# A change to a kernel

A Trainium2 kernel in Tile for eight cores. Each change is traced through the code before it is run; then its result is given, and at the end why.

## The inputs

From the reference program:

~~~python
kernel_name = 'mk_macaron_d2_jaxref_r8_16af80'
~~~

The reference program's inputs, by name, type and shape, before any split over the cores:

~~~text
L0_attn_x: bfloat16 [4, 1024, 128]
L0_attn_Wqkv: bfloat16 [384, 128]
L0_attn_Wout: bfloat16 [128, 128]
L0_attn_bout: bfloat16 [128]
L0_ffn_router_w: bfloat16 [8, 128]
L0_ffn_expert_bias: bfloat16 [8]
L0_ffn_w1: bfloat16 [8, 256, 128]
L0_ffn_w3: bfloat16 [8, 256, 128]
L0_ffn_w2: bfloat16 [8, 128, 256]
L0_ffn_sw1: bfloat16 [2, 256, 128]
L0_ffn_sw3: bfloat16 [2, 256, 128]
L0_ffn_sw2: bfloat16 [2, 128, 256]
L1_attn_in_proj_weight: bfloat16 [3072, 128]
L1_attn_in_proj_bias: bfloat16 [3072]
L1_attn_out_proj_weight: bfloat16 [128, 1024]
L1_attn_out_proj_bias: bfloat16 [128]
L1_ffn_w_gate: bfloat16 [352, 128]
L1_ffn_w_up: bfloat16 [352, 128]
L1_ffn_w_down: bfloat16 [128, 352]
~~~

## The kernel

This version passes the check below.

~~~python
import numpy as np
import ml_dtypes
import concourse.bass as bass
from concourse import mybir
F32 = mybir.dt.float32
BF16 = mybir.dt.bfloat16
F16 = mybir.dt.float16
I32 = mybir.dt.int32
ACT = mybir.ActivationFunctionType
ALU = mybir.AluOpType
AX = mybir.AxisListType
GROUPS = [list(range(8))]
BIG = -1.0e30
STAGE = 99
def input_shard_spec():
    return {}
def kernel(tc, ins, outs):
    nc = tc.nc
    out = outs[0]
    V, S, G, T = nc.vector, nc.scalar, nc.gpsimd, nc.tensor
    bf = ml_dtypes.bfloat16
    ident = np.eye(128, dtype=np.float32)
    mk = np.full((8, 128, 128), BIG, np.float32)
    for r in range(8):
        for R in range(8):
            for ii in range(16):
                for qq in range(16):
                    if ii < qq or (ii == qq and R <= r):
                        mk[r, qq::32, R * 16 + ii] = 0.0
    eye16 = np.zeros((128, 4, 16), np.float32)
    for g in range(4):
        for q in range(16):
            eye16[32 * g + q, :, q] = 1.0
    neg = np.full((128, 128), BIG, np.float32)
    for t in range(128):
        for s in range(128):
            if t % 32 == s % 32:
                neg[t, s] = 0.0
    mneg = np.zeros((128, 2), np.float32)
    for p in range(128):
        c = (p % 32) // 8
        mneg[p, 0] = -1.0 if c % 2 else 0.0
        mneg[p, 1] = -1.0 if c >= 2 else 0.0
    rowsel = np.kron(np.eye(4, dtype=np.float32), np.ones((32, 1), np.float32))
    cb = np.concatenate([ident, neg, eye16.reshape(128, 64), np.tile(ident, (1, 4))], axis=1)
    cb_d = nc.inline_tensor(cb.astype(bf), name="cbf")
    cf = np.concatenate([ident, mneg, np.zeros((128, 2)), np.full((128, 4), -0.5, np.float32),
                         np.tile(-1e-6 * np.arange(8, dtype=np.float32), (128, 1)), np.ones((128, 128)), rowsel], axis=1)
    qmask = np.zeros((32, 8, 128), np.float32)
    for j in range(8):
        for q in range(128):
            if q < 16 * j:
                qmask[16, j, q] = 1.0
            elif q < 16 * j + 16:
                qmask[q - 16 * j, j, q] = 1.0
    qm_d = nc.inline_tensor(qmask.reshape(32, 1024).astype(bf), name="cqm")
    kre_d = nc.dram_tensor("kre_keep", [4, 128, 4096], BF16)
    cf_d = nc.inline_tensor(cf.astype(np.float32), name="cf32")
    mk_d = nc.inline_tensor(mk.astype(bf), name="cmask")
    import contextlib
    with contextlib.ExitStack() as ctx:
        P1 = ctx.enter_context(tc.sbuf_pool(name="one", bufs=1))
        PW = ctx.enter_context(tc.sbuf_pool(name="work", bufs=2))
        PG = ctx.enter_context(tc.sbuf_pool(name="gate", bufs=4))
        PS = ctx.enter_context(tc.psum_pool(name="ps", bufs=1))
        cnt = [0]
        def nm(s):
            cnt[0] += 1
            return f"{s}{cnt[0]}"
        def psA(dt=F32):
            return PS.tile([128, 1024], dt, name=nm("pa"), tag="a", bufs=2)
        def psB(dt=F32):
            return PS.tile([128, 512 if dt == F32 else 1024], dt, name=nm("pb"), tag="b", bufs=2)
        def psC():
            return PS.tile([128, 512], F32, name=nm("pc"), tag="c", bufs=2)
        SHARE = {"kall0": "w1n", "kall1": "w3n", "kall2": "w2n", "qT": "kall3", "kT5": "w1n", "v5": "w3n", "oT": "w2n", "every": "w1n", "of": "vmine0", "x5T": "k40"}
        def one(shape, dt, name):
            return P1.tile(shape, dt, name=name, tag=SHARE.get(name, name))
        pid = nc.sync.partition_id()
        x0 = one([128, 4, 128], BF16, "x0")
        nc.sync.dma_start(
            out=x0[:], in_=ins["L0_attn_x"][:, :, :].rearrange("b (i r) d -> i b r d", r=8)[:, :, bass.ds(pid, 1), :].rearrange("i b r d -> i b (r d)"))
        cbt = one([128, cb.shape[1]], BF16, "cbt")
        cft = one([128, cf.shape[1]], F32, "cft")
        nc.sync.dma_start(out=cbt[:], in_=cb_d[:, :])
        nc.sync.dma_start(out=cft[:], in_=cf_d[:, :])
        idb = cbt[:, 0:128]
        negm = cbt[:, 128:256]
        eye16t = cbt[:, 256:320]
        id4 = cbt[:, 320:832]
        idf = cft[:, 0:128]
        mnegk = cft[:, 128:129]
        mnegq = cft[:, 129:130]
        mhalf = cft[:, 132:136]
        tiebrk = cft[:, 136:144]
        idf_ones = cft[:, 144:145]
        rsel = cft[:, 272:276]
        w1n = one([128, 10, 2, 128], BF16, "w1n")
        w3n = one([128, 10, 2, 128], BF16, "w3n")
        w2n = one([128, 10, 256], BF16, "w2n")
        def ld(t, key, lo, n, pat):
            nc.sync.dma_start(out=t[:, lo:lo + n], in_=ins[key][:, :, :].rearrange(pat, **({"c": 2} if "c" in pat else {})))
        rwn = one([8, 128], BF16, "rwn")
        nc.sync.dma_start(out=rwn[:], in_=ins["L0_ffn_router_w"][:, :])
        ebb = one([128, 8], BF16, "ebb")
        nc.sync.dma_start(out=ebb[:], in_=ins["L0_ffn_expert_bias"][:].unsqueeze(0).broadcast_to([128, 8]))
        for e in range(0, 8, 2):
            nc.sync.dma_start(out=w1n[:, 2 + e:4 + e], in_=ins["L0_ffn_w1"][e:e + 2].rearrange("e (p c) d -> p e c d", c=2))
            nc.sync.dma_start(out=w3n[:, 2 + e:4 + e], in_=ins["L0_ffn_w3"][e:e + 2].rearrange("e (p c) d -> p e c d", c=2))
            nc.sync.dma_start(out=w2n[:, 2 + e:4 + e], in_=ins["L0_ffn_w2"][e:e + 2].rearrange("e d h -> d e h"))
        ld(w1n, "L0_ffn_sw1", 0, 2, "e (p c) d -> p e c d")
        ld(w3n, "L0_ffn_sw3", 0, 2, "e (p c) d -> p e c d")
        ld(w2n, "L0_ffn_sw2", 0, 2, "e d h -> d e h")
        wqkvn = one([128, 3, 128], BF16, "wqkvn")
        nc.sync.dma_start(out=wqkvn[:], in_=ins["L0_attn_Wqkv"][:, :].rearrange("(c p) d -> p c d", p=128))
        won = one([128, 128], BF16, "won")
        nc.sync.dma_start(out=won[:], in_=ins["L0_attn_Wout"][:, :])
        boutb = one([128, 128], BF16, "boutb")
        nc.sync.dma_start(out=boutb[:], in_=ins["L0_attn_bout"][:].unsqueeze(0).broadcast_to([128, 128]))
        mkt = one([128, 128], BF16, "mkt")
        nc.sync.dma_start(out=mkt[:], in_=mk_d[:, :, :][bass.ds(pid, 1), :, :].rearrange("r p k -> p (r k)"))
        wgn = one([128, 3, 128], BF16, "wgn")
        wun = one([128, 3, 128], BF16, "wun")
        for t, k in ((wgn, "L1_ffn_w_gate"), (wun, "L1_ffn_w_up")):
            nc.sync.dma_start(out=t[:, 0:2], in_=ins[k][0:256].rearrange("(c p) d -> p c d", p=128))
            nc.sync.dma_start(out=t[0:96, 2], in_=ins[k][256:352])
        wdn = one([128, 352], BF16, "wdn")
        nc.sync.dma_start(out=wdn[:], in_=ins["L1_ffn_w_down"][:, :])
        wpn = one([128, 24, 128], BF16, "wpn")
        nc.sync.dma_start(out=wpn[:], in_=ins["L1_attn_in_proj_weight"][:, :].rearrange("(c p) d -> p c d", p=128))
        wopn = one([128, 1024], BF16, "wopn")
        nc.sync.dma_start(out=wopn[:], in_=ins["L1_attn_out_proj_weight"][:, :])
        ipb = one([128, 24], BF16, "ipb")
        nc.sync.dma_start(out=ipb[:], in_=ins["L1_attn_in_proj_bias"][:].rearrange("(c p) -> p c", p=128), allow_slow_non_contiguous=True)
        opbb = one([128, 128], BF16, "opbb")
        nc.sync.dma_start(out=opbb[:], in_=ins["L1_attn_out_proj_bias"][:].unsqueeze(0).broadcast_to([128, 128]))
        flip = [0]
        def evac(dst, src):
            flip[0] ^= 1
            if flip[0]:
                V.tensor_copy(dst, src)
            else:
                S.copy(dst, src)
        def ln_b(x, dst, b):
            st = PW.tile([128, 6], F32, name=nm("st"), tag="st", bufs=4)
            mv = PW.tile([128, 2], F32, name=nm("mv"), tag="mv", bufs=4)
            rs = PW.tile([128, 1], F32, name=nm("rs"), tag="rs", bufs=4)
            V.bn_stats(st[:], x[:, b, :])
            V.bn_aggr(mv[:], st[:])
            G.tensor_scalar(mv[:, 1:2], mv[:, 1:2], 1e-5, None, ALU.add)
            G.tensor_tensor(rs[:], mv[:, 1:2], mhalf[:, 0:1], ALU.pow)
            V.tensor_scalar(dst, x[:, b, :], mv[:, 0:1], rs[:], ALU.subtract, ALU.mult)
            return rs
        def ln_t(x, b, preload=None):
            xn = PW.tile([128, 128], F32, name=nm("xn"), tag="xn", bufs=4)
            rs = ln_b(x, xn[:], b)
            if preload is not None:
                junk = PW.tile([128, 1], F32, name=nm("junk"), tag="junk")
                S.activation(junk[:], rs[:], preload, scale=0.0)
            pt = psB()
            T.transpose(pt[:, 0:128], xn[:], idf)
            return pt
        xA = one([128, 4, 128], F32, "xA")
        xB = one([128, 4, 128], F32, "xB")
        xC = one([128, 4, 128], F32, "xC")
        G.tensor_copy(xA[:], x0[:])
        w1T = one([128, 10, 2, 128], BF16, "w1T")
        w3T = one([128, 10, 2, 128], BF16, "w3T")
        w2T = one([128, 10, 2, 128], BF16, "w2T")
        def prep_expert(e):
            pt = psB(BF16)
            for c in range(2):
                T.transpose(pt[:, c * 128:(c + 1) * 128], w1n[:, e, c, :], idb)
                T.transpose(pt[:, 256 + c * 128:384 + c * 128], w3n[:, e, c, :], idb)
                T.transpose(pt[:, 512 + c * 128:640 + c * 128], w2n[:, e, c::2], idb)
            evac(w1T[:, e].rearrange("p a b -> p (a b)"), pt[:, 0:256])
            evac(w3T[:, e].rearrange("p a b -> p (a b)"), pt[:, 256:512])
            evac(w2T[:, e].rearrange("p a b -> p (a b)"), pt[:, 512:768])
        rT = one([128, 8], BF16, "rT")
        ebias = one([128, 8], F32, "ebias")
        lnst = {}
        def ln_1(x, b):
            st = PW.tile([128, 6], F32, name=nm("st"), tag="st", bufs=4)
            mv = PW.tile([128, 2], F32, name=nm("mv"), tag="mv", bufs=4)
            rs = PW.tile([128, 1], F32, name=nm("rs"), tag="rs", bufs=4)
            V.bn_stats(st[:], x[:, b, :])
            V.bn_aggr(mv[:], st[:])
            G.tensor_scalar(mv[:, 1:2], mv[:, 1:2], 1e-5, None, ALU.add)
            G.tensor_tensor(rs[:], mv[:, 1:2], mhalf[:, 0:1], ALU.pow)
            lnst[b] = (mv, rs)
        def ln_2(x, b, pool):
            mv, rs = lnst[b]
            xn = PW.tile([128, 128], F32, name=nm("xn"), tag="xn", bufs=4)
            V.tensor_scalar(xn[:], x[:, b, :], mv[:, 0:1], rs[:], ALU.subtract, ALU.mult)
            lnst[b] = xn
            if pool is not None:
                ln_t2(b, pool)
        def ln_t2(b, pool):
            xn = lnst[b]
            pt = lnst[b] = pool()
            T.transpose(pt[:, 0:128], xn[:], idf)
        def ln_3(xh, xl, b):
            pt = lnst[b]
            S.copy(xh, pt[:, 0:128])
            V.tensor_tensor(xl, pt[:, 0:128], xh, ALU.subtract)
        def xhl():
            xh = PW.tile([128, 512], BF16, name=nm("xh"), tag="xh", bufs=1)
            xl = PW.tile([128, 512], BF16, name=nm("xl"), tag="xl", bufs=1)
            return xh, xl
        def ffn0(x, xo, first, pre=None):
            xh, xl = pre or xhl()
            for b in range(0 if pre is None else 4, 4):
                bs = slice(b * 128, (b + 1) * 128)
                pt = ln_t(x0 if first else x, b)
                S.copy(xh[:, bs], pt[:, 0:128])
                V.tensor_tensor(xl[:, bs], pt[:, 0:128], xh[:, bs], ALU.subtract)
            yacc = PW.tile([128, 4, 128], F32, name=nm("yacc"), tag="yacc", bufs=1)
            G.tensor_copy(yacc[:], x[:])
            cw = PW.tile([128, 4, 8], F32, name=nm("cw"), tag="cw")
            def router():
                if first:
                    ptr = psB(BF16)
                    T.transpose(ptr[:, 0:8], rwn[:], idb[0:8, 0:8])
                    V.tensor_copy(rT[:], ptr[:, 0:8])
                    V.tensor_tensor(ebias[:], ebb[:], tiebrk, ALU.add)
                pl = psB()
                for b in range(4):
                    for k, xx in enumerate((xh, xl)):
                        T.matmul(pl[:, b * 8:(b + 1) * 8], lhsT=xx[:, b * 128:(b + 1) * 128], rhs=rT[:],
                                 start=(b == 0 and k == 0), stop=(k == 1), skip_group_check=True)
                lg = PW.tile([128, 4, 8], F32, name=nm("lg"), tag="lg")
                V.tensor_tensor(lg[:], pl[:, 0:32].rearrange("p (b e) -> p b e", e=8), ebias[:].unsqueeze(1).broadcast_to([128, 4, 8]), ALU.add)
                m8 = PW.tile([128, 4, 8], F32, name=nm("m8"), tag="m8")
                for b in range(4):
                    V.max(m8[:, b, :], lg[:, b, :])
                dd = PW.tile([128, 4], F32, name=nm("dd"), tag="dd")
                V.tensor_tensor(dd[:], m8[:, :, 0], m8[:, :, 1], ALU.subtract)
                th = PW.tile([128, 4], F32, name=nm("th"), tag="th")
                S.activation(th[:], dd[:], ACT.Tanh, scale=0.5)
                w2nd = PW.tile([128, 4], F32, name=nm("w2nd"), tag="w2nd")
                G.tensor_scalar(th[:], th[:], 0.5, None, ALU.mult)
                G.tensor_scalar(w2nd[:], th[:], -0.5, 0.25, ALU.mult, ALU.add)
                is1 = PW.tile([128, 4, 8], F32, name=nm("is1"), tag="is1")
                V.tensor_tensor(is1[:], lg[:], m8[:, :, 0:1].broadcast_to([128, 4, 8]), ALU.is_ge)
                V.tensor_tensor(cw[:], lg[:], m8[:, :, 1:2].broadcast_to([128, 4, 8]), ALU.is_ge)
                G.tensor_tensor(cw[:], cw[:], w2nd[:].unsqueeze(2).broadcast_to([128, 4, 8]), ALU.mult)
                G.tensor_tensor(is1[:], is1[:], th[:].unsqueeze(2).broadcast_to([128, 4, 8]), ALU.mult)
                G.tensor_tensor(cw[:], cw[:], is1[:], ALU.add)
            pend = []
            state = {}
            def flush():
                e, c, gh, gl, bl = pend.pop(0)
                st0 = e != 1 and c == 0
                if st0:
                    state["acc"] = psC()
                acc = state["acc"]
                for k, gg in enumerate((gh, gl)):
                    for n, b in enumerate(bl):
                        T.matmul(acc[:, n * 128:(n + 1) * 128], lhsT=gg[:, n * 128:(n + 1) * 128], rhs=w2T[:, e, c, :],
                                 start=(st0 and k == 0 and n == 0), stop=(e != 0 and c == 1 and k == 1), skip_group_check=True)
                if c == 1 and e != 0:
                    for n, b in enumerate(bl):
                        an = acc[:, n * 128:(n + 1) * 128]
                        if e == 1:
                            V.scalar_tensor_tensor(xo[:, b], an, 0.5, yacc[:, b], ALU.mult, ALU.add)
                        else:
                            V.scalar_tensor_tensor(yacc[:, b], an, cw[:, b, e - 2:e - 1], yacc[:, b], ALU.mult, ALU.add)
            chunks = [(e, c, (0, 1, 2, 3)) for e in range(2, 10) for c in range(2)]
            chunks += [(e, c, bl) for bl in ((0, 1), (2, 3)) for e in range(2) for c in range(2)]
            for idx, (e, c, bl) in enumerate(chunks):
                if first and c == 0 and bl[0] == 0:
                    prep_expert(e)
                if pre is not None and idx in (2, 5, 8):
                    fp4_quant((2, 5, 8).index(idx))
                if pre is not None and idx in (13, 15, 17):
                    fp4_tr((13, 15, 17).index(idx))
                n = 128 * len(bl)
                cs = slice(bl[0] * 128, bl[0] * 128 + n)
                if idx % 3 == 2 and not first:
                    h1, h3 = psB()[:, 0:n], psB()[:, 0:n]
                else:
                    ph = psA()
                    h1, h3 = ph[:, 0:n], ph[:, 512:512 + n]
                for hh, wt in ((h1, w1T), (h3, w3T)):
                    T.matmul(hh, lhsT=wt[:, e, c, :], rhs=xh[:, cs], start=True, stop=False)
                    T.matmul(hh, lhsT=wt[:, e, c, :], rhs=xl[:, cs], start=False, stop=True)
                sl = PG.tile([128, n], F32, name=nm("sl"), tag="sl", bufs=4)
                S.activation(sl[:], h1, ACT.Silu)
                gt = PG.tile([128, n], F32, name=nm("gt"), tag="gt", bufs=3)
                V.tensor_tensor(gt[:], sl[:], h3, ALU.mult)
                gh = PG.tile([128, n], BF16, name=nm("gh"), tag="gh")
                S.copy(gh[:], gt[:])
                gl = PG.tile([128, n], BF16, name=nm("gl"), tag="gl")
                (V if e < 2 else G).tensor_tensor(gl[:], gt[:], gh[:], ALU.subtract)
                if idx == 1:
                    router()
                pend.append((e, c, gh, gl, bl))
                if len(pend) > 2:
                    flush()
            while pend:
                flush()
        def quant(src, dst, F, parts=128, meng=V, meng2=V):
            nb = F // 16
            b3 = lambda a: a.rearrange("p (n k) -> p n k", k=16)
            mx = PW.tile([128, 22], F32, name=nm("mx"), tag="mx", bufs=4)
            sc = PW.tile([128, 22], F32, name=nm("sc"), tag="sc", bufs=4)
            iv = PW.tile([128, 22], F32, name=nm("iv"), tag="iv", bufs=4)
            n = PW.tile([128, 352], F32, name=nm("qn"), tag="qn", bufs=3)
            m = PW.tile([128, 352], F32, name=nm("qm"), tag="qm", bufs=3)
            pp = slice(0, parts)
            V.tensor_reduce(mx[pp, 0:nb], b3(src), AX.X, ALU.max, apply_absolute_value=True)
            V.tensor_scalar(sc[pp, 0:nb], mx[pp, 0:nb], float(np.float32((1 + 2.0 ** -22) / 6.0)), 1e-12, ALU.mult, ALU.max)
            V.reciprocal(iv[pp, 0:nb], sc[pp, 0:nb])
            V.tensor_tensor(b3(n[pp, 0:F]), b3(src), iv[pp, 0:nb].unsqueeze(2).broadcast_to([parts, nb, 16]), ALU.mult)
            V.tensor_scalar(m[pp, 0:F].bitcast(I32), n[pp, 0:F].bitcast(I32), 0x7F800000, None, ALU.bitwise_and)
            meng.tensor_scalar(m[pp, 0:F], m[pp, 0:F], 1.0, 1.5 * 2.0 ** 22, ALU.max, ALU.mult)
            meng2.tensor_tensor(n[pp, 0:F], n[pp, 0:F], m[pp, 0:F], ALU.add)
            V.tensor_tensor(n[pp, 0:F], n[pp, 0:F], m[pp, 0:F], ALU.subtract)
            meng.tensor_tensor(b3(dst), b3(n[pp, 0:F]), sc[pp, 0:nb].unsqueeze(2).broadcast_to([parts, nb, 16]), ALU.mult)
        wqkvT = one([128, 3, 128], BF16, "wqkvT")
        wx4 = one([128, 2, 4, 128], BF16, "wx4")
        woT = one([128, 128], BF16, "woT")
        vmine = [one([128, 274], BF16, f"vmine{b}") for b in range(4)]
        k4 = [one([128, 4, 128], BF16, f"k4{b}") for b in range(4)]
        q4 = [one([128, 4, 128], BF16, f"q4{b}") for b in range(4)]
        zer = one([128, 128], BF16, "zer")
        def prep_attn():
            for b in range(4):
                G.memset(vmine[b][:], 1.0)
            G.memset(zer[:], 0.0)
            pt = psB(BF16)
            for c in range(3):
                T.transpose(pt[:, c * 128:(c + 1) * 128], wqkvn[:, c, :], idb)
            T.transpose(pt[:, 384:512], won[:], idb)
            V.tensor_copy(wqkvT[:].rearrange("p a b -> p (a b)"), pt[:, 0:384])
            V.tensor_copy(woT[:], pt[:, 384:512])
            for w in range(2):
                for s in range(4):
                    G.tensor_copy(wx4[:, w, s, :].rearrange("p (t c d) -> p t c d", t=4, c=4),
                                  wqkvT[:, w, s * 32:(s + 1) * 32].rearrange("p (t d) -> p t d", t=4).unsqueeze(2).broadcast_to([128, 4, 4, 8]))
        wgT = one([128, 352], F32, "wgT")
        wuT = one([128, 352], F32, "wuT")
        wdT = one([128, 3, 128], F32, "wdT")
        CH = [(0, 128), (128, 128), (256, 96)]
        wpT = one([128, 24, 128], BF16, "wpT")
        wopT = one([128, 8, 128], BF16, "wopT")
        obiasb = one([128, 128], F32, "obiasb")
        cap1 = one([128, 128], BF16, "cap1")
        idh = one([128, 128], F16, "idh")
        qb = one([128, 8], F32, "qb")
        wqs = {}
        def fp4_quant(i):
            wq = wqs[i] = PW.tile([128, 3, 128], F32, name=nm("wq"), tag=f"wq{i}", bufs=1)
            if i < 2:
                t = (wgn, wun)[i]
                quant(t[:, 0:2].rearrange("p a b -> p (a b)"), wq[:, 0:2].rearrange("p a b -> p (a b)"), 256)
                quant(t[0:96, 2], wq[0:96, 2], 128, 96)
            else:
                quant(wdn[:], wq[:].rearrange("p a b -> p (a b)")[:, 0:352], 352)
        def fp4_tr(i):
            wq = wqs[i]
            pt = psB()
            if i < 2:
                for c, (o, n) in enumerate(CH):
                    T.transpose(pt[:, o:o + n], wq[0:n, c, :], idf[0:n, 0:n])
                S.copy((wgT, wuT)[i][:], pt[:, 0:352])
            else:
                for c, (o, n) in enumerate(CH):
                    T.transpose(pt[0:n, c * 128:(c + 1) * 128], wq[:].rearrange("p a b -> p (a b)")[:, o:o + n], idf)
                    S.copy(wdT[0:n, c], pt[0:n, c * 128:(c + 1) * 128])
        def prep_l1():
            for c in range(0, 24, 8):
                pt = psB(BF16)
                for k in range(8):
                    T.transpose(pt[:, k * 128:(k + 1) * 128], wpn[:, c + k, :], idb)
                evac(wpT[:, c:c + 8].rearrange("p a b -> p (a b)"), pt[:])
            pt = psB(BF16)
            for k in range(8):
                T.transpose(pt[:, k * 128:(k + 1) * 128], wopn[:, k * 128:(k + 1) * 128], idb)
            evac(wopT[:].rearrange("p a b -> p (a b)"), pt[:])
            bvb = PW.tile([128, 8, 128], BF16, name=nm("bvb"), tag="kre", bufs=2)
            G.tensor_copy(bvb[:], ipb[:, 16:24].unsqueeze(2).broadcast_to([128, 8, 128]))
            pb = psB()
            for c in range(8):
                T.matmul(pb[:, 0:128], lhsT=bvb[:, c, :], rhs=wopT[:, c, :], start=(c == 0), stop=(c == 7))
            V.tensor_tensor(obiasb[:], opbb[:], pb[:, 0:128], ALU.add)
            G.tensor_scalar(cap1[:], negm, 80.0, -30000.0, ALU.add, ALU.max)
            G.tensor_copy(idh[:], idb)
            V.tensor_copy(qb[:], ipb[:, 0:8])
        ffn0(xA, xB, True)
        prep_attn()
        kall = [one([128, 8, 4, 128], BF16, f"kall{b}") for b in range(4)]
        vall = [one([128, 8, 274], BF16, f"vall{b}") for b in range(4)]
        vh = [v[:, :, 0:272].rearrange("p j (h c) -> p j h c", c=17) for v in vall]
        qmaxs = one([128, 4], F32, "qmaxs")
        scal = one([128, 4], F32, "scal")
        def proj4(pq, which, dst, mg, xh, xl):
            for s in range(4):
                T.matmul(pq[:, s * 128:(s + 1) * 128], lhsT=wx4[:, which, s, :], rhs=xh[:], start=(s == 0), stop=False, skip_group_check=True)
                T.matmul(pq[:, s * 128:(s + 1) * 128], lhsT=wx4[:, which, s, :], rhs=xl[:], start=False, stop=True, skip_group_check=True)
            hi = PG.tile([128, 512], BF16, name=nm("hi"), tag="gh")
            S.copy(hi[:], pq)
            V.scalar_tensor_tensor(dst[:].rearrange("p s i -> p (s i)"), hi[:], mg, pq, ALU.mult, ALU.add)
        qx, qpsum, qn2, qpn, incs = {}, {}, {}, {}, {}
        def qkv_a(b):
            xh = PW.tile([128, 128], BF16, name=nm("xhb"), tag="xhb", bufs=4)
            xl = PW.tile([128, 128], BF16, name=nm("xlb"), tag="xlb", bufs=4)
            ln_3(xh[:], xl[:], b)
            qx[b] = (xh, xl)
        def qkv_b(cc, b):
            xh, xl = qx[b]
            pq = qpsum[b] = psA()
            proj4(pq[:, 0:512], 1, k4[b], mnegk, xh, xl)
            i1 = cc.remote_dma_broadcast_einops(kall[b][:].rearrange("p r s i -> p r (s i)"), k4[b][:].rearrange("p s i -> p (s i)"),
                                                remote_sem=cc.sems[2 * b], repeat="R p f -> S p R f")
            incs[2 * b] = i1
        def qkv_v(cc, b):
            xh, xl = qx[b]
            pv = psB()
            wf = wqkvT[:].rearrange("p a b -> p (a b)")
            T.matmul(pv[:, 0:384], lhsT=xh[:], rhs=wf, start=True, stop=False)
            T.matmul(pv[:, 0:384], lhsT=xl[:], rhs=wf, start=False, stop=True)
            vm = vmine[b][:, 0:272].rearrange("p (h c) -> p h c", c=17)
            pvv = pv[:, 256:384].rearrange("p (h d) -> p h d", d=8)
            sq = PG.tile([128, 256], F32, name=nm("sq"), tag="gl")
            S.activation(sq[:], pv[:, 0:256], ACT.Square)
            S.copy(vm[:, :, 0:8], pvv)
            nr = PW.tile([128, 32], F32, name=nm("nr"), tag="nr")
            V.tensor_reduce(nr[:], sq[:].rearrange("p (n d) -> p n d", d=8), AX.X, ALU.add)
            V.tensor_reduce(vmine[b][:, 272:273], nr[:, 16:32], AX.X, ALU.max)
            V.tensor_tensor(vm[:, :, 8:16], pvv, vm[:, :, 0:8], ALU.subtract)
            i2 = cc.remote_dma_broadcast_einops(vall[b][:], vmine[b][:],
                                                remote_sem=cc.sems[2 * b + 1], repeat="R (j i) f -> S (R i) j f", sizes={"i": 16})
            incs[2 * b + 1] = i2
            qn = qn2[b] = PW.tile([128, 1], F32, name=nm("qn2"), tag="qn2")
            V.tensor_reduce(qn[:], nr[:, 0:16], AX.X, ALU.max)
        def qkv_c(b):
            proj4(qpsum[b][:, 512:1024], 0, q4[b], mnegq, *qx[b])
        def qkv_d(b):
            pn = qpn[b] = psB()
            T.matmul(pn[0:1, 0:128], lhsT=qn2[b][:], rhs=idf, start=True, stop=True, skip_group_check=True)
            qm = qn2[b] = PW.tile([1, 1], F32, name=nm("qmx"), tag="qmx")
            V.tensor_reduce(qm[:], pn[0:1, 0:128], AX.X, ALU.max)
            V.tensor_scalar(qm[:], qm[:], 1e-10, None, ALU.max)
        def qkv_e(b):
            T.matmul(qpn[b][:, 300:301], lhsT=cft[0:1, 144:272], rhs=qn2[b][:], start=True, stop=True, skip_group_check=True)
            V.tensor_copy(qmaxs[:, b:b + 1], qpn[b][:, 300:301])
        UNITS = [(0,), (1, 7), (2, 6), (3, 5), (4,)]
        dall = one([128, 132], F32, "dall")
        SC0 = float(np.float32(8 ** -0.5))
        def tail_a(b):
            ot, st = ots_[b], tst[b]
            tr = PW.tile([128, 4, 4, 32], F32, name=nm("tr"), tag="ots")
            V.transpose(tr[:].rearrange("p t b c -> p (t b c)"), ot[:])
            st["tr"] = tr
        def tail_b(b):
            st = tst[b]
            tr = st["tr"]
            rr = dall[:, b * 16:(b + 1) * 16].rearrange("p (t b) -> p t b", t=4)
            V.reciprocal(rr, tr[:, :, :, 16])
            on = PW.tile([128, 4, 4, 8], F32, name=nm("on"), tag="on")
            onv = on[:].rearrange("p b t d -> p t b d")
            V.tensor_tensor(onv, tr[:, :, :, 0:8], tr[:, :, :, 8:16], ALU.add)
            V.tensor_tensor(onv, onv, rr.unsqueeze(3).broadcast_to([128, 4, 4, 8]), ALU.mult)
            oT0 = PW.tile([128, 128], F32, name=nm("oT0"), tag="oT0", bufs=1)
            V.transpose(oT0[:], on[:].rearrange("p b t d -> p (b t d)"))
            oh = st["oh"] = PW.tile([128, 128], BF16, name=nm("oh"), tag="oh")
            ol = st["ol"] = PW.tile([128, 128], BF16, name=nm("ol"), tag="ol")
            V.tensor_copy(oh[:], oT0[:])
            V.tensor_tensor(ol[:], oT0[:], oh[:], ALU.subtract)
        def tail_d(b):
            st = tst[b]
            pw = psB()
            T.matmul(pw[:, 0:128], lhsT=st["oh"][:], rhs=woT[:], start=True, stop=False)
            T.matmul(pw[:, 0:128], lhsT=st["ol"][:], rhs=woT[:], start=False, stop=True)
            V.tensor_tensor(xA[:, b, :], xB[:, b, :], pw[:, 0:128], ALU.add)
        def s_part(b, u, half, kre):
            sp = psA()
            for qd in range(2):
                t = half * 2 + qd
                col = qd * 512
                tl = slice(32 * t, 32 * t + 32)
                for ji, j in enumerate(u):
                    w = 128 - 16 * j
                    for s in range(4):
                        T.matmul(sp[:, col + s * w:col + (s + 1) * w], lhsT=kre[tl, s, j].rearrange("p r i -> p (r i)"),
                                 rhs=q4[b][tl, s, 16 * j:128], start=(s == 0 and ji == 0), stop=False, skip_group_check=True)
                    o = sp[:, col:col + 4 * w].rearrange("p (a w) -> p a w", a=4)
                    T.matmul(o[:, :, 0:16], lhsT=mkt[32 * t:32 * t + 16, :], rhs=eye16t[32 * t:32 * t + 16, :].rearrange("p (a w) -> p a w", a=4),
                             start=False, stop=True, skip_group_check=True)
                    col += 4 * w
            return sp
        def e_part(b, u, half, sp, eng):
            wtot = sum(128 - 16 * j for j in u)
            pe = PG.tile([128, 2, 512], F32, name=nm("pe"), tag="pe", bufs=4)
            S.activation(pe[:, :, 0:4 * wtot], sp[:].rearrange("p (q c) -> p q c", q=2)[:, :, 0:4 * wtot], ACT.Exp, scale=scal[:, b:b + 1])
            ph = pe[:].rearrange("p q c -> p (q c)").bitcast(BF16)[:, 1::2].rearrange("p (q c) -> p q c", q=2)
            pl = PG.tile([128, 2, 512], BF16, name=nm("pl"), tag="sl", bufs=4)
            eng.tensor_tensor(pl[:, :, 0:4 * wtot], pe[:, :, 0:4 * wtot], ph[:, :, 0:4 * wtot], ALU.subtract)
            return ph, pl
        def pv_part(b, ot, u, half, pp):
            for qd in range(2):
                t = half * 2 + qd
                col = 0
                for j in u:
                    w = 128 - 16 * j
                    for s in range(4):
                        T.matmul(ot[32 * s:32 * s + 17, t * 128 + 16 * j:(t + 1) * 128],
                                 lhsT=vh[b][:, j, 4 * s + t, :], rhs=pp[:, qd, col + s * w:col + (s + 1) * w],
                                 start=False, stop=False, skip_group_check=True)
                    col += 4 * w
        steps = [(b, ui, half) for b in range(4) for ui in range(5) for half in range(2)]
        LOLAG = 3
        kres, ots_, tst = {}, {}, {b: {} for b in range(4)}
        P = {}
        def prep_scale(b):
            km = PW.tile([128, 1], F32, name=nm("km"), tag="km")
            V.tensor_reduce(km[:], vall[b][:, :, 272], AX.X, ALU.max)
            V.scalar_tensor_tensor(km[:], km[:], 1e-10, qmaxs[:, b:b + 1], ALU.max, ALU.mult)
            V.reciprocal(km[:], km[:])
            V.tensor_scalar(scal[:, b:b + 1], km[:], float(51200.0 * 8 ** -0.5), SC0, ALU.mult, ALU.min)
            G.tensor_scalar(dall[:, 128 + b:129 + b], scal[:, b:b + 1], SC0, None, ALU.is_ge)
        def prep_kre(b, ss=(0, 1, 2, 3)):
            if ss[0] == 0:
                kres[b] = PW.tile([128, 4, 8, 8, 16], BF16, name=nm("kre"), tag="kre")
            kre = kres[b]
            for s in ss:
                src = kall[b][:, :, s, :].rearrange("p r (j i) -> p j r i", i=16)
                (G if s == 1 else V).tensor_copy(kre[:, s], src)
            if ss[-1] == 3:
                nc.sync.dma_start(out=kre_d[b, :, :], in_=kre[:].rearrange("p s j r i -> p (s j r i)"))
        ones_t = []
        def onesb():
            return ones_t[-1][:]
        def row_max1(g, hf, qT, kT5):
            gs = slice(g * 128, (g + 1) * 128)
            sp = psA()
            for par in range(2):
                for cc4 in range(4):
                    c = hf * 4 + cc4
                    T.matmul(sp[:, par * 512 + cc4 * 128:par * 512 + (cc4 + 1) * 128],
                             lhsT=qT[64 * par:64 * par + 64, c, gs], rhs=kT5[64 * par:64 * par + 64, c, gs],
                             start=(cc4 == 0), stop=True, skip_group_check=True)
            for par in range(2):
                T.matmul(sp[:, par * 512:(par + 1) * 512], lhsT=negm, rhs=id4, start=False, stop=True, skip_group_check=True)
            mx = PW.tile([128, 8], F32, name=nm("smx"), tag="rr")
            V.tensor_reduce(mx[:], sp[:].rearrange("p (h k) -> p h k", k=128), AX.X, ALU.max)
            V.tensor_scalar(mx[:], mx[:], -1.0, None, ALU.mult)
            dg = PW.tile([128, 2, 4, 128], BF16, name=nm("dg"), tag="ots")
            for h in range(8):
                V.tensor_scalar(dg[:, h // 4, h % 4, :], idb, mx[:, h:h + 1], None, ALU.mult)
            return dg
        def split_diag(mx):
            f = PW.tile([128, 128], F32, name=nm("dgf"), tag="xn", bufs=4)
            hi = PW.tile([128, 128], BF16, name=nm("dgh"), tag="xlb", bufs=4)
            lo = PW.tile([128, 128], BF16, name=nm("dgl"), tag="xlb", bufs=4)
            V.tensor_scalar(f[:], idf, mx[:], None, ALU.mult)
            V.tensor_copy(hi[:], f[:])
            V.tensor_tensor(lo[:], f[:], hi[:], ALU.subtract)
            return hi, lo
        def attn0_safe():
            qmt = PW.tile([32, 8, 128], BF16, name=nm("qmt"), tag="ots")
            nc.sync.dma_start(out=qmt[:].rearrange("p j q -> p (j q)"), in_=qm_d[:, :])
            kmt = PW.tile([32, 128], BF16, name=nm("kmt"), tag="kmt", bufs=1)
            G.memset(kmt[:], BIG)
            V.tensor_copy(kmt[0:16], mkt[0:16, :])
            for b in range(4):
                kre = PW.tile([128, 4, 8, 8, 16], BF16, name=nm("kre"), tag="kre")
                nc.sync.dma_start(out=kre[:].rearrange("p s j r i -> p (s j r i)"), in_=kre_d[b, :, :])
                ot = psC()
                T.matmul(ot[:], lhsT=zer[:], rhs=id4, start=True, stop=False, skip_group_check=True)
                for s in range(4):
                    for t in range(4):
                        qz = PW.tile([128, 128], BF16, name=nm("qzs"), tag="xhb", bufs=4)
                        V.tensor_scalar(qz[:], q4[b][:, s, :], rsel[:, t:t + 1], None, ALU.mult)
                        sp = psA()
                        for hb in range(2):
                            T.matmul(sp[:, hb * 512:(hb + 1) * 512], lhsT=qz[:], rhs=kre[:, s, 4 * hb:4 * hb + 4].rearrange("p j r i -> p (j r i)"),
                                     start=True, stop=False, skip_group_check=True)
                        for j in range(8):
                            T.matmul(sp[:, j * 128:(j + 1) * 128], lhsT=qmt[:, j, :], rhs=kmt[:], start=False, stop=True, skip_group_check=True)
                        mx = PW.tile([128, 1], F32, name=nm("smx"), tag="rr")
                        V.tensor_reduce(mx[:], sp[:], AX.X, ALU.max)
                        V.tensor_scalar(mx[:], mx[:], -1.0, None, ALU.mult)
                        dgs = split_diag(mx)
                        sq = psA()
                        offs = {}
                        for j in range(8):
                            w = 128 - 16 * j
                            offs[j] = (j // 4) * 512 + sum(128 - 16 * jj for jj in range(4 * (j // 4), j))
                            o = sq[:, offs[j]:offs[j] + w]
                            T.matmul(o, lhsT=kre[:, s, j].rearrange("p r i -> p (r i)"), rhs=qz[:, 16 * j:128], start=(j % 4 == 0), stop=False, skip_group_check=True)
                            T.matmul(o[:, 0:16], lhsT=mkt[0:16, :], rhs=eye16t[0:16, 0:16], start=False, stop=False, skip_group_check=True)
                            for dg in dgs:
                                T.matmul(o, lhsT=onesb(), rhs=dg[:, 16 * j:128], start=False, stop=True, skip_group_check=True)
                        pe = PG.tile([128, 2, 512], F32, name=nm("pe"), tag="pe", bufs=4)
                        pl = PG.tile([128, 2, 512], BF16, name=nm("pl"), tag="sl", bufs=4)
                        ph = pe[:].rearrange("p q c -> p (q c)").bitcast(BF16)[:, 1::2].rearrange("p (q c) -> p q c", q=2)
                        for hb, n in ((0, 416), (1, 160)):
                            S.activation(pe[:, hb, 0:n], sq[:, hb * 512:hb * 512 + n], ACT.Exp, scale=float(8 ** -0.5))
                            V.tensor_tensor(pl[:, hb, 0:n], pe[:, hb, 0:n], ph[:, hb, 0:n], ALU.subtract)
                        for pp in (ph, pl):
                            for j in range(8):
                                w = 128 - 16 * j
                                o = offs[j] % 512
                                T.matmul(ot[32 * s:32 * s + 17, t * 128 + 16 * j:(t + 1) * 128], lhsT=vh[b][:, j, 4 * s + t, :],
                                         rhs=pp[:, j // 4, o:o + w], start=False, stop=False, skip_group_check=True)
                ots_[b] = ot
                tail_a(b)
                tail_b(b)
                tail_d(b)
        def good_rows():
            cl = PW.tile([128, 132], F32, name=nm("cl"), tag="cl", bufs=1)
            G.tensor_scalar(cl[:], dall[:], 1e-25, 1e25, ALU.max, ALU.min)
            ok = PW.tile([128, 132], F32, name=nm("ok"), tag="ok", bufs=1)
            V.tensor_tensor(ok[:], cl[:], dall[:], ALU.is_equal)
            oks = PW.tile([128, 1], F32, name=nm("oks"), tag="oks")
            V.tensor_reduce(oks[:], ok[:], AX.X, ALU.add)
            pn = psB()
            T.matmul(pn[0:1, 0:1], lhsT=oks[:], rhs=idf_ones, start=True, stop=True)
            oki = PW.tile([1, 1], I32, name=nm("oki"), tag="oki")
            V.tensor_copy(oki[:], pn[0:1, 0:1])
            return nc.values_load(oki[0:1, 0:1], min_val=0, max_val=16896)
        def with_ones():
            o = PW.tile([128, 128], BF16, name=nm("ones"), tag="onesb", bufs=1)
            G.memset(o[:], 1.0)
            ones_t.append(o)
        def attn0(cc):
            ET = mybir.EngineType
            pre = xhl()
            ev = {}
            def at(k, fn, *a):
                ev.setdefault(k, []).append((fn, a))
            def got(b):
                cc.wait_inc(cc.sems[2 * b], incs[2 * b], acquire=[kall[b][:]])
                cc.wait_inc(cc.sems[2 * b + 1], incs[2 * b + 1], acquire=[vall[b][:]])
            def addb():
                G.tensor_tensor(xB[:], xB[:], boutb[:].unsqueeze(1).broadcast_to([128, 4, 128]), ALU.add)
            at(1, qkv_d, 1)
            at(4, qkv_e, 1)
            at(3, addb)
            for b, k in ((2, 1), (3, 5)):
                at(k, qkv_b, cc, b)
                at(k + 1, qkv_v, cc, b)
                at(k + 1, qkv_c, b)
                at(k + 2, got, b)
                at(k + 3, qkv_d, b)
                at(k + 7, qkv_e, b)
            for b in range(4):
                if b:
                    for i in range(3):
                        at(10 * b - 8 + i, prep_kre, b, ((0, 1), (2,), (3,))[i])
                    at(10 * b - 5, prep_scale, b)
                z = 10 * b + 9 + LOLAG
                at(z + 2, tail_a, b)
                at(z + 3, tail_b, b)
                at(z + 6, tail_d, b)
                at(z + 7, ln_1, xA, b)
                at(z + 9, ln_2, xA, b, None)
                at(z + 11, ln_t2, b, psB)
                at(z + 12, lambda b: ln_3(pre[0][:, b * 128:(b + 1) * 128], pre[1][:, b * 128:(b + 1) * 128], b), b)
            with tc.manual_schedule(engines={ET.PE, ET.Activation, ET.DVE, ET.Pool}):
                ln_1(xB, 0)
                ln_1(xB, 1)
                junk = PW.tile([128, 1], F32, name=nm("junk"), tag="junk")
                S.activation(junk[:], lnst[0][1][:], ACT.Exp, scale=0.0)
                ln_2(xB, 0, psC)
                ln_1(xB, 2)
                ln_2(xB, 1, psC)
                ln_1(xB, 3)
                qkv_a(0)
                qkv_b(cc, 0)
                qkv_a(1)
                ln_2(xB, 2, psC)
                ln_2(xB, 3, psC)
                qkv_v(cc, 0)
                qkv_b(cc, 1)
                qkv_v(cc, 1)
                qkv_a(2)
                qkv_a(3)
                qkv_c(0)
                qkv_d(0)
                qkv_c(1)
                qkv_e(0)
                got(0)
                got(1)
                prep_kre(0)
                prep_scale(0)
                for k in range(len(steps) + LOLAG + 14):
                    if k < len(steps):
                        b, ui, half = steps[k]
                        sp = s_part(b, UNITS[ui], half, kres[b])
                        P[k] = e_part(b, UNITS[ui], half, sp, G if (ui, half) in ((0, 1), (2, 0), (3, 1)) else V)
                        if (ui, half) == (0, 0):
                            ot = ots_[b] = psC()
                            T.matmul(ot[:], lhsT=zer[:], rhs=id4, start=True, stop=False, skip_group_check=True)
                    for fn, a in ev.get(k, []):
                        fn(*a)
                    if 0 <= k - 1 < len(steps):
                        b, ui, half = steps[k - 1]
                        pv_part(b, ots_[b], UNITS[ui], half, P[k - 1][0])
                    kl = k - LOLAG
                    if 0 <= kl < len(steps):
                        b, ui, half = steps[kl]
                        pv_part(b, ots_[b], UNITS[ui], half, P[kl][1])
                    if k == len(steps):
                        junk = PW.tile([128, 1], F32, name=nm("junk"), tag="junk")
                        S.activation(junk[:], mhalf[:, 0:1], ACT.Silu)
            return pre
        def ffn1(x, xo):
            xqTs = []
            for b in range(4):
                xn = PW.tile([128, 128], F32, name=nm("xn"), tag="xn", bufs=4)
                ln_b(x, xn[:], b)
                xq = PW.tile([128, 128], F32, name=nm("xq"), tag="xq", bufs=2)
                quant(xn[:], xq[:], 128, meng=V if b == 0 else G)
                pt = psB()
                T.transpose(pt[:, 0:128], xq[:], idf)
                xqT = PW.tile([128, 128], F32, name=nm("xqT"), tag="xqT", bufs=4)
                S.copy(xqT[:], pt[:, 0:128])
                xqTs.append(xqT)
            for b in range(4):
                ph = psA()
                T.matmul(ph[:, 0:352], lhsT=xqTs[b][:], rhs=wgT[:], start=True, stop=True)
                T.matmul(ph[:, 512:864], lhsT=xqTs[b][:], rhs=wuT[:], start=True, stop=True)
                sl = PG.tile([128, 352], F32, name=nm("s1"), tag="sl", bufs=4)
                S.activation(sl[:], ph[:, 0:352], ACT.Silu)
                h = PG.tile([128, 352], F32, name=nm("h"), tag="gt", bufs=3)
                V.tensor_tensor(h[:], sl[:], ph[:, 512:864], ALU.mult)
                hq = PG.tile([128, 352], F32, name=nm("hq"), tag="pe", bufs=4)
                quant(h[:], hq[:], 352, meng=G if b < 3 else V, meng2=G if b < 2 else V)
                pt = psB()
                hT = PW.tile([128, 3, 128], F32, name=nm("hT"), tag="hT")
                for c, (o, n) in enumerate(CH):
                    T.transpose(pt[0:n, c * 128:(c + 1) * 128], hq[:, o:o + n], idf)
                S.copy(hT[:, 0:2].rearrange("p a b -> p (a b)"), pt[:, 0:256])
                S.copy(hT[0:96, 2], pt[0:96, 256:384])
                acc = psC()
                for c, (o, n) in enumerate(CH):
                    T.matmul(acc[:, 0:128], lhsT=hT[0:n, c, :], rhs=wdT[0:n, c, :], start=(c == 0), stop=(c == 2))
                V.scalar_tensor_tensor(xo[:, b], acc[:, 0:128], 0.5, x[:, b], ALU.mult, ALU.add)
        x5T = one([128, 4, 4, 32], F16, "x5T")
        qT = one([128, 8, 512], F16, "qT")
        kT5 = one([128, 8, 512], F16, "kT5")
        v5 = one([128, 4, 16, 65], F16, "v5")
        oT = one([128, 8, 4, 128], F16, "oT")
        def l1_attention(safe):
            for s in range(4):
                pt = ln_t(xA, s, ACT.Exp if s == 3 else None)
                S.copy(x5T[:, :, s, :], pt[:, 0:128].rearrange("p (g q) -> p g q", g=4))
            G.tensor_tensor(xC[:], xA[:], obiasb[:].unsqueeze(1).broadcast_to([128, 4, 128]), ALU.add)
            x5f = x5T[:].rearrange("p g s q -> p (g s q)")
            G.memset(v5[:, :, :, 64:65], 1.0)
            for c in range(8):
                pq = psA()
                T.matmul(pq[:, 0:512], lhsT=wpT[:, c, :], rhs=x5f, start=True, stop=True)
                T.matmul(pq[:, 512:1024], lhsT=wpT[:, 8 + c, :], rhs=x5f, start=True, stop=True)
                V.tensor_scalar(qT[:, c, :], pq[:, 0:512], qb[:, c:c + 1], 0.125, ALU.add, ALU.mult)
                S.copy(kT5[:, c, :], pq[:, 512:1024])
            for g in range(4):
                pv = psA()
                for k in range(2):
                    T.matmul(pv[:, k * 512:(k + 1) * 512], lhsT=x5f[:, g * 128:(g + 1) * 128],
                             rhs=wpT[:, 16 + 4 * k:20 + 4 * k].rearrange("p a b -> p (a b)"), start=True, stop=True)
                V.tensor_copy(v5[:, g, 0:8, 0:64], pv[:, 0:512].rearrange("p (h d) -> p h d", d=64))
                S.copy(v5[:, g, 8:16, 0:64], pv[:, 512:1024].rearrange("p (h d) -> p h d", d=64))
            for g in range(4):
                gs = slice(g * 128, (g + 1) * 128)
                pes = []
                for hf in range(2):
                    dg = row_max1(g, hf, qT, kT5) if safe else None
                    sp = psA()
                    for cc4 in range(4):
                        c = hf * 4 + cc4
                        for par in range(2):
                            T.matmul(sp[:, par * 512 + cc4 * 128:par * 512 + (cc4 + 1) * 128],
                                     lhsT=kT5[64 * par:64 * par + 64, c, gs], rhs=qT[64 * par:64 * par + 64, c, gs],
                                     start=(cc4 == 0), stop=True, skip_group_check=True)
                    if safe:
                        for par in range(2):
                            T.matmul(sp[:, par * 512:(par + 1) * 512], lhsT=negm, rhs=id4, start=False, stop=False, skip_group_check=True)
                            T.matmul(sp[:, par * 512:(par + 1) * 512], lhsT=onesb(), rhs=dg[:, par].rearrange("p c q -> p (c q)"), start=False, stop=True, skip_group_check=True)
                    sm = PG.tile([128, 8, 128], F32, name=nm("sm"), tag="pe", bufs=4)
                    V.scalar_tensor_tensor(sm[:], sp[:].rearrange("p (h q) -> p h q", q=128), -80.0, cap1[:].unsqueeze(1).broadcast_to([128, 8, 128]), ALU.max, ALU.min)
                    pe = PG.tile([128, 2, 4, 128], BF16, name=nm("pe"), tag="sl", bufs=4)
                    S.activation(pe[:].rearrange("p a b c -> p (a b c)"), sm[:].rearrange("p h q -> p (h q)"), ACT.Exp)
                    pes.append(pe)
                rr = dall[:, 64 + g * 16:80 + g * 16]
                on = PW.tile([128, 16, 64], F16, name=nm("on5"), tag="ots")
                for h0, hn, pool in ((0, 7, psC), (7, 7, psC), (14, 2, psB)):
                    po = pool()
                    for k in range(hn):
                        hh = h0 + k
                        T.matmul(po[:, k * 65:(k + 1) * 65], lhsT=pes[hh // 8][:, hh % 2, (hh // 2) % 4, :], rhs=v5[:, g, hh, :],
                                 start=(k == 0), stop=True, skip_group_check=True)
                    pov = po[:, 0:hn * 65].rearrange("p (h d) -> p h d", d=65)
                    V.reciprocal(rr[:, h0:h0 + hn], pov[:, :, 64])
                    V.tensor_tensor(on[:, h0:h0 + hn], pov[:, :, 0:64], rr[:, h0:h0 + hn].unsqueeze(2).broadcast_to([128, hn, 64]), ALU.mult)
                pt = psB(F16)
                for c in range(8):
                    T.transpose(pt[:, c * 128:(c + 1) * 128], on[:, 2 * c:2 * c + 2].rearrange("p a b -> p (a b)"), idh[:])
                for hf in range(2):
                    S.copy(oT[:, 4 * hf:4 * hf + 4, :, g * 32:(g + 1) * 32], pt[:, hf * 512:(hf + 1) * 512].rearrange("p (c s q) -> p c s q", c=4, s=4))
            junk = PW.tile([128, 1], F32, name=nm("junk"), tag="junk")
            S.activation(junk[:], dall[:, 127:128], ACT.Silu, scale=0.0)
            for s in range(4):
                pf = psC()
                for c in range(8):
                    T.matmul(pf[:, 0:128], lhsT=oT[:, c, s, :], rhs=wopT[:, c, :], start=(c == 0), stop=(c == 7))
                V.tensor_tensor(xC[:, s], xC[:, s], pf[:, 0:128], ALU.add)
        with tc.collective(replica_groups=GROUPS, shared_outs=[t[:] for t in kall + vall], sems=8) as cc:
            pre = attn0(cc)
        ffn0(xA, xC, False, pre)
        ffn1(xC, xA)
        prep_l1()
        fin = one([128, 4, 128], BF16, "fin")
        l1_attention(False)
        good = good_rows()
        ffn1(xC, fin)
        with tc.If(good < 16896, preferred_fallthrough_block=False):
            with_ones()
            attn0_safe()
            ffn0(xA, xC, False)
            ffn1(xC, xA)
            l1_attention(True)
            ffn1(xC, fin)
        every = one([128, 4, 8, 128], BF16, "every")
        with tc.collective(replica_groups=GROUPS, shared_outs=[every[:]], sems=1) as cc:
            inc = cc.remote_dma_broadcast_einops(every[:], fin[:], remote_sem=cc.sems[0], repeat="R p b f -> S p b R f")
            cc.wait_inc(cc.sems[0], inc, acquire=[every[:]])
        nc.sync.dma_start(out=out[:, :, :].rearrange("b (i r) d -> i b (r d)", r=8), in_=every[:].rearrange("p b r d -> p b (r d)"))
~~~

## The check

Each version is built for the chip and then run in the instruction-level simulator with its race detector on. The run must end, and the outputs must be finite and agree with the reference within bounds. A version can fail by a data race, a semaphore race, a deadlock, NaN or inf, wrong values, a read of memory that it has not written, or a refusal by the build. The simulator fills memory that was never written with NaN and refuses most reads of bytes that still belong to an earlier tile. Tile gives a tile its slot at its first write; tiles of one tag take their slots in the order in which the code first writes them, while other ready work may be reordered; a deadlock over slots is found when the kernel is built. The race detector takes semaphore waits and drains, with what follows from them, as order. Queue order serves between TensorE's matmuls and transposes, except in the row-tile case below; on another engine it does not order a compute instruction's write after an earlier compute instruction's read, whatever the distance. It also counts as data races, when nothing orders them, two engines on one PSUM bank and 32-partition quadrant, reads included; two matmuls from different row tiles of one tiling mode into one bank and quadrant; and two Pool instructions in which different Q7 cores both read or both write the same 16 partitions, the cores being counted from each operand's start partition. A wait on an engine's compute instruction covers its earlier compute instructions. Most reads of SBUF or PSUM bytes last written under another tensor's name are refused, padding included.

## Change 1, to the kernel above

~~~diff
--- before.py
+++ after.py
@@ -634,6 +634,9 @@
             def got(b):
                 cc.wait_inc(cc.sems[2 * b], incs[2 * b], acquire=[kall[b][:]])
                 cc.wait_inc(cc.sems[2 * b + 1], incs[2 * b + 1], acquire=[vall[b][:]])
+            def new_ot(b):
+                ot = ots_[b] = psC()
+                V.memset(ot[:], 0.0)
             def addb():
                 G.tensor_tensor(xB[:], xB[:], boutb[:].unsqueeze(1).broadcast_to([128, 4, 128]), ALU.add)
             at(1, qkv_d, 1)
@@ -686,14 +689,17 @@
                 got(1)
                 prep_kre(0)
                 prep_scale(0)
+                warm = psB()
                 for k in range(len(steps) + LOLAG + 14):
                     if k < len(steps):
                         b, ui, half = steps[k]
                         sp = s_part(b, UNITS[ui], half, kres[b])
                         P[k] = e_part(b, UNITS[ui], half, sp, G if (ui, half) in ((0, 1), (2, 0), (3, 1)) else V)
                         if (ui, half) == (0, 0):
-                            ot = ots_[b] = psC()
-                            T.matmul(ot[:], lhsT=zer[:], rhs=id4, start=True, stop=False, skip_group_check=True)
+                            if b == 0:
+                                new_ot(0)
+                            at(k + 6, new_ot, b + 1) if b < 3 else None
+                        T.matmul(warm[:], lhsT=zer[:], rhs=id4, start=True, stop=True, skip_group_check=True)
                     for fn, a in ev.get(k, []):
                         fn(*a)
                     if 0 <= k - 1 < len(steps):
~~~

### Trace

1. The diff, in order.
- Hunk 1 adds `new_ot(b)`: a `psC()` tile (tag "c", 2 slots, one bank each), stored in `ots_[b]`, and a VectorE `memset` of [128, 512] fp32 to 0.0.
- Hunk 2a adds `warm = psB()` before the loop: tag "b", `bufs=2`, one 2 KiB bank.
- Hunk 2b replaces the opening zero matmul (`start=True`) of `ot` with `new_ot(0)` at k=0, and `at(k + 6, new_ot, b + 1)` at k=0, 10, 20.
- Hunk 2c adds, for each k < 40, a matmul `zer` × `id4` into `warm`.

2. Does `ot` still accumulate correctly without a `start=True` matmul? `pv_part` uses `start=False` everywhere. The Trainium skill's PSUM page says that on trn2 a zero memset followed by matmuls without the first flag gives the same answer whether stale bits add or overwrite, since the seed is 0. The memset covers all 128 partitions and 512 columns. `tail_a` reads all of `ot[:]`, including rows 17 to 31 of each quadrant, and the memset wrote those. An fp32 write to PSUM from VectorE is legal. This closes.

3. Is tag "c" timed well? `ots_[0]` is written at k=0, before its first `pv_part` at k=1. `new_ot(1)` runs at k=6, `new_ot(2)` at k=16, `new_ot(3)` at k=26. `tail_a(b)` runs at z+2 = 10b+14, so `ot(0)` is last read at k=14 and its slot is wanted at k=16; `ot(1)` ends at k=24, wanted at k=26. Two live tiles at most. The four `ln_2(..., psC)` tiles before the loop are all read by `qkv_a(0..3)` before k=0. At k=6 the `at` list entry is registered at k=0, so it is not missed. This closes.

4. Is the added matmul legal? `zer` [128, 128] and `id4` [128, 512] are bf16, written in `prep_attn` and by DMA; the output is 512 fp32 columns, one bank. Nobody reads `warm`, so no wrong data follows. What remains is how long it holds its slot: first write at k=0, last at k=39. One "b" slot is therefore taken for the whole of k=0..39.

5. Does one remaining "b" slot suffice? The users in the loop, run by hand:
- k=1: `at(1, qkv_d, 1)`: `pn = qpn[b] = psB()`, with its first matmul and a read by V. This tile stays live until `qkv_e(1)`, which writes `qpn[b][:, 300:301]` and copies it out.
- k=2: `at(k + 1, qkv_v, cc, b)` for (b, k) = (2, 1): `pv = psB()`, first written by a TensorE matmul.
- k=4: `at(4, qkv_e, 1)`, then `qkv_d(2)`.

At k=2 the slots hold `warm` and `pn(1)`. `pv(2)` is a third live tile.

6. How was this met before? Then `pn(0)` was freed by `qkv_e(0)` before the loop, leaving `pn(1)` and `pv(2)` as the only two; at k=4 `qkv_e(1)` comes before `qkv_d(2)`, so two slots were just enough. The same pattern recurs: `pn(2)` from k=4 to k=8 spans `qkv_v(3)` at k=6.

7. Could the order yield? The block is `tc.manual_schedule(engines={ET.PE, ET.Activation, ET.DVE, ET.Pool})`, which names TensorE, so its instructions stay as written. The `qkv_v(2)` matmul waits for a slot. One slot needs the warm matmul of k=39, later on the same queue. The other needs `qkv_e(1)`: a TensorE matmul at k=4 and the V copy after it, also behind the blocked matmul. Neither can issue, so the cycle closes on TensorE. The builder finds slot cycles when the kernel is built.

8. Could any tile be released early? A release depends on all accessors; `warm` is one tile object created outside the loop, and `qpn[1]` is the same tile in both calls. No early release follows from the code.

9. Weighing: the zeroed accumulators and tag "c" hold. Tag "b" needs three live tiles at k=2 with two slots, on a fixed order, on every schedule that keeps the written TensorE order. The forecast is a deadlock over slots, found at the build, before any value is computed.

Verdict before the run: it deadlocks (chance of passing: 4 in 100).

### Result

The version deadlocked.

~~~text
concourse.bass_interp.DeadlockException: Deadlock detected!
Tile v5_936 (needed by I-4275, InstMemset from kernel.py::759) is waiting for a slot of tag 'w3n' of pool 'one' (bufs=1); all of that tag's slots are held by kall1_923.
Tile pb238_1191 (needed by I-1192, InstMatmult from kernel.py::421) is waiting for a slot of tag 'b' of pool 'ps' (bufs=2); all of that tag's slots are held by pb223_1104, pb231_1139.
If the tiles on a line above must be live at the same time, raise bufs= for their tag or give some of them another tag.
Core 0, ins I-1193, InstMatmult from kernel.py::422 deadlocked waiting for instruction I-1192, InstMatmult from kernel.py::421 to start in instruction I-1193
Core 0, ins I-1195, InstActivation from kernel.py::426 deadlocked waiting for instruction I-1193, InstMatmult from kernel.py::422 to complete in instruction I-1195
Core 0, ins I-1196, InstTensorCopy from kernel.py::427 deadlocked waiting for instruction I-1193, InstMatmult from kernel.py::422 to complete in instruction I-1196
Core 0, ins I-1196, InstTensorCopy from kernel.py::427 deadlocked waiting for instruction I-1195, InstActivation from kernel.py::426 to start in instruction I-1196
Core 0, ins I-1198, InstTensorReduce from kernel.py::429 deadlocked waiting for instruction I-1195, InstActivation from kernel.py::426 to complete in instruction I-1198
Core 0, ins I-1199, InstTensorReduce from kernel.py::430 deadlocked waiting for instruction I-1198, InstTensorReduce from kernel.py::429 to complete in instruction I-1199
Core 0, ins I-1200, InstTensorTensor from kernel.py::431 deadlocked waiting for instruction I-1196, InstTensorCopy from kernel.py::427 to complete in instruction I-1200
Core 0, ins I-1200, InstTensorTensor from kernel.py::431 deadlocked waiting for instruction I-1195, InstActivation from kernel.py::426 to complete in instruction I-1200
[cut]
~~~

## Trying a fix

Steps 4, 5 and 7 found it: `pb238_1191`, the `pv` of `qkv_v(2)`, waits for tag 'b' (bufs=2), held by `pb223_1104` and `pb231_1139`, `warm` and `pn(1)`. PSUM's eight banks are taken, so `warm` must release its slot within each step.

~~~diff
--- before.py
+++ after.py
@@ -690,5 +690,4 @@
                 prep_kre(0)
                 prep_scale(0)
-                warm = psB()
                 for k in range(len(steps) + LOLAG + 14):
                     if k < len(steps):
@@ -700,4 +699,5 @@
                                 new_ot(0)
                             at(k + 6, new_ot, b + 1) if b < 3 else None
+                        warm = psB()
                         T.matmul(warm[:], lhsT=zer[:], rhs=id4, start=True, stop=True, skip_group_check=True)
                     for fn, a in ev.get(k, []):
~~~

Each `warm` now ends with its one matmul. At most one other tag 'b' tile crosses a step boundary: `pn(1)` to k=4, `pn(2)` to k=8, `pn(3)` to k=12, later one `ln_t2` tile. So a slot is always obtainable from earlier work. The new waits on `pv` readers close no cycle. The risk left is the zeroed `ot` without `start=True`, which the deadlock hid; its zero seed suits either bit state. Chance of passing: 88 in 100.

The patched version passed the check.

The run confirms the patch as a whole, in the simulator and not on a chip: 40 short-lived `warm` tiles fit beside the zeroed `ot`. It cures the fault and keeps both parts of the change, but each warm matmul may now wait for earlier readers of a tag "b" slot. “`warm` must release its slot within each step” is too strong: `qkv_e` reads of `pn` only what it writes itself, so its own `psB()` was another place to mend.

## Why change 1 failed

The rule, from the code and the message: a tile keeps its slot until its last accessor, and if for every slot of the tag the release lies behind the waiting instruction on the same ordered queue, or waits for an instruction that lies there, none of them ever comes. The VectorE copy that ends `pn(1)` is of the second kind: it waits for the matmul of `qkv_e(1)`. Before the change no `warm` existed, so `pn(1)` and `pv(2)` just filled the two slots of tag "b". The w3n line likely follows from the same stop, since `prep_kre(1)`, a reader of `kall1`, comes later.

On a chip. The build stops while the instructions are being ordered, so no program exists and nothing reaches a chip.

The trace in hindsight. Step 5 decided it with its count at k=2, and step 7's reason, both releases lying behind the blocked matmul on TensorE, holds.

Recounted for tag "c": `new_ot(2)` at k=16 follows `tail_a(0)` at 14, and `new_ot(3)` at 26 follows `tail_a(1)` at 24. The patched version leaves the zero memset and this timing of steps 2 and 3 as they are and passes the check. The trace did not foresee the w3n line.

To carry over. When a tile that lives across a whole manually scheduled loop is added to a shared PSUM tag, count at each step the other tiles of that tag still awaiting a later accessor. If the tiles needed at once exceed the slots, and every release lies behind the blocked instruction on its own queue or waits for an instruction that does, the build deadlocks.
